# A change to a kernel

A Trainium2 kernel in raw Bass. Each change is traced through the code before it is run; then its result is given, and at the end why.

## The inputs

From the reference program:

~~~python
kernel_name = 'mk_seq_preln_d1_jaxref_r2_5c68e9'
_drawn_inputs = setup_inputs
def setup_inputs(seed: int=0):
    np.random.seed(seed)
    _w = jnp.asarray
    def _L0_attn_setup():
        import jax, jax.numpy as jnp
        import numpy as np
        import math
        B, N, E, D = (4, 4096, 512, 64)
        key = jax.random.key(seed)
        kx, kq, kk, kv, ko = jax.random.split(key, 5)
        x = jax.random.normal(kx, (B, N, E), dtype=jnp.float32)
        wq = jnp.sign(jax.random.normal(kq, (D, E), dtype=jnp.float32)) / math.sqrt(E)
        wk = jnp.sign(jax.random.normal(kk, (D, E), dtype=jnp.float32)) / math.sqrt(E)
        wv = jnp.sign(jax.random.normal(kv, (D, E), dtype=jnp.float32)) / math.sqrt(E)
        wo = jnp.sign(jax.random.normal(ko, (E, D), dtype=jnp.float32)) / math.sqrt(D)
        return {'x': x, 'wq': wq, 'wk': wk, 'wv': wv, 'wo': wo}
    _L0_attn_in = _L0_attn_setup()
    def _L0_ffn_setup():
        import jax, jax.numpy as jnp
        import numpy as np
        EPS = 1e-06
        SINKHORN_ITERS = 8
        def _sinkhorn(logits, num_iters=SINKHORN_ITERS, eps=EPS):
            t = jnp.log(jnp.clip(logits, eps, None))
            for _ in range(num_iters):
                t = t - jax.nn.logsumexp(t, axis=-2, keepdims=True)
                t = t - jax.nn.logsumexp(t, axis=-1, keepdims=True)
            return jnp.exp(t)
        key = jax.random.key(seed)
        k1, k2, k3 = jax.random.split(key, 3)
        b, n, d, e, h = (4, 2048, 512, 8, 1)
        x = jax.random.normal(k1, (b, n, d), dtype=jnp.float32)
        gate_w = jax.random.normal(k2, (h, d, e), dtype=jnp.float32) * d ** (-0.5)
        experts = jax.random.normal(k3, (e, d, d), dtype=jnp.float32) * d ** (-0.5)
        return {'x': x, 'gate_w': gate_w, 'experts': experts}
    _L0_ffn_in = _L0_ffn_setup()
    _d = {'L0_attn_x': _L0_attn_in['x'], 'L0_attn_wq': _L0_attn_in['wq'], 'L0_attn_wk': _L0_attn_in['wk'], 'L0_attn_wv': _L0_attn_in['wv'], 'L0_attn_wo': _L0_attn_in['wo'], 'L0_ffn_gate_w': _L0_ffn_in['gate_w'], 'L0_ffn_experts': _L0_ffn_in['experts']}
    _x0 = _d['L0_attn_x']
    _d['L0_attn_x'] = jax.random.normal(jax.random.fold_in(jax.random.key(seed), 1), (8, 4096, 512), dtype=_x0.dtype)
    del _x0
    return _d
def setup_inputs(seed=0):
    import zlib
    import numpy as np
    out = dict(_drawn_inputs(seed))
    spreads = {}
    factors = {'L0_ffn_gate_w': 32.529, 'L0_ffn_experts': 31.91}
    for name, (base, spread) in spreads.items():
        noise = np.random.default_rng([zlib.crc32(name.encode()), seed]).standard_normal(out[name].shape)
        drawn = base * np.exp(spread * noise) if base else spread * noise
        out[name] = jnp.asarray(drawn.astype(out[name].dtype))
    for name, factor in factors.items():
        out[name] = (out[name] * factor).astype(out[name].dtype)
    return out
~~~

## The kernel

This version passes the check below. Parts that the changes do not touch are left out, as marked.

~~~python
from contextlib import ExitStack
def linear_attention_moe_kernel(nc, x, wq, wk, wv, wo, gate_w, experts, out):
    import concourse.bass as bass
    from concourse import mybir
    F32, F16, I32 = mybir.dt.float32, mybir.dt.float16, mybir.dt.int32
    ALU, ACT, AX = mybir.AluOpType, mybir.ActivationFunctionType, mybir.AxisListType
    P = 128
    B, N, E = x.shape
    D = wq.shape[0]
    X = experts.shape[0]
    CH = E // P
    TB = N // P
    K = B * TB
    GT = 4
    GB = TB // GT
    NG = B * GB
    RING = GB + 4
    CAP = N // X
    LN_EPS, CLIP_EPS, ITERS = 1e-5, 1e-6, 8
    OUT_SCALE = (3.0 / D) ** 0.5
    SY, SW, SQ, SGATE, SLOG, SX = 64.0, 256.0, 64.0, 16.0, 1.0 / 16, 16.0
    NC = 3 * D + X
    RB = 6
    AHEAD = 8
    TILES = -(-(K + X) // (RB * AHEAD)) * RB * AHEAD
    TABLE = TILES + AHEAD
    WIN = CAP // P + 1
    WX = WIN * X
    HT = TB // 2
    EMPTY = float(1 << 20)
    ctx = ExitStack()
    with ctx:
        def sb(name, shape, dt):
            return ctx.enter_context(nc.sbuf_tensor(name, shape, dt))
        def pb(name, shape, dt):
            return ctx.enter_context(nc.psum_tensor(name, shape, dt))
        def sem(name):
            return ctx.enter_context(nc.semaphore(name))
        ROUNDS, BITS, BB = ITERS, 30, 6
        big = sb("big", [P, RING * GT * E], F32)
        xr = big[:, :].rearrange("p (l t e) -> p l t e", l=RING, t=GT)
        HE = X * CH * E // 2
        e_hi = big[:, 0:HE].bitcast(F16).rearrange("p (x c n) -> p x c n", x=X, c=CH)
        e_lo = big[:, HE:2 * HE].bitcast(F16).rearrange("p (x c n) -> p x c n", x=X, c=CH)
        half = 2 * HE
# ... lines 46 to 50 left out
        y0 = sb("y0", [P, GT, E], F32)
# ... lines 52 to 54 left out
        qkv = sb("qkv", [P, GT, 3, 2, D], F16)
# ... lines 56 to 59 left out
        en_half = sb("en_half", [P, D], F32)
        g_hi = sb("g_hi", [P, E + X], F16)
        g_lo = sb("g_lo", [P, E + X], F16)
        ident = sb("ident", [P, P], F32)
# ... lines 64 to 74 left out
        rs = sb("rs", [P, 2, GT], F32)
        nm = sb("nm", [P, GT], F32)
        nmr = sb("nmr", [P, 2, GT], F32)
        mhalf = sb("mhalf", [P, GT], F32)
        LG = max(K + TB, (2 * P + 6 * WX) * HT // (4 * X) + 1)
        lg = sb("lg", [P, LG, 2 * X], F32)
        bank = [pb(f"bank{i}", [P, 512], F32) for i in range(8)]
        p_xT, p_qkv, p_out, p_en, p_qT = bank[0:2], bank[2:4], bank[4:6], bank[6], bank[7]
# ... lines 83 to 87 left out
        gwc = sd[:, 5 * E:5 * E + CH * X].rearrange("p (c j) -> p c j", c=CH)
        inv_e = sb("inv_e", [P, P], F32)
        BX, KX = B * X, K * X
        gates = sb("gates", [P, KX], F32)
        work_a = sb("work_a", [P, KX], F32)
        work_b, work_c = qT_w[:, 0:KX], qT_w[:, KX:2 * KX]
        work_d = y0[:, :, :].rearrange("p i e -> p (i e)")[:, 0:KX]
        g_halves = gates[:, :].rearrange("p (b h t j) -> p h t b j", b=B, h=2, t=HT)
        g_order = work_a[:, :].rearrange("p (t h b j) -> p t h b j", t=HT, h=2, b=B)
        gT = y_w[0:2 * BX, 0:HT * P]
        sd0 = sb("sd0", [P, K + 2 * GT], F32)
        r1 = sb("r1", [P, K], F32)
        row = sb("row", [P, K], F32)
# ... lines 101 to 105 left out
        lo16 = sb("lo16", [P, K], F16)
        hi16 = sb("hi16", [P, K], F16)
        tok_a = sb("tok_a", [P, B], F32)
        tok_b = sb("tok_b", [P, TB], F16)
        part = sb("part", [P, BX], F32)
        inv = sb("inv", [P, BX], F32)
        HUGE = 2.0 ** 100
        pair = sb("pair", [P, P], F32)
        bits_f = sb("bits_f", [P, BITS + 1], F32)
        bits_i = sb("bits_i", [P, BITS + 1], I32)
        cand = sb("cand", [P, 1], I32)
        bits_2f = sb("bits_2f", [P, BITS], F32)
        bits_2 = sb("bits_2", [P, BITS], I32)
# ... lines 119 to 136 left out
        before = sb("before", [P, P], F32)
# ... lines 138 to 177 left out
        s_st = [sem(f"x1_stored{i}") for i in range(2)]
        s_bn = sem("x_stats_done")
        s_mv = sem("x_moments_done")
        s_pool = sem("pool_chain")
        s_rs = sem("x_rstd_done")
        s_y = sem("y_done")
        s_y3 = sem("y_done_of_a_groups_last_tile")
        s_y3x = sem("product_done_of_a_groups_last_tile")
        s_T = sem("y_transposed")
        s_hi = sem("y_high_part_done")
        s_lo = sem("y_rest_done")
        s_qkv = sem("qkv_done")
        s_qh = sem("qkv_high_part_done")
        s_ql = sem("qkv_rest_done")
        s_qt = sem("energy_and_qT_done")
        s_qc = sem("qT_copied")
        s_en = sem("energy_summed")
        s_eh1 = sem("half_of_energy_copied")
        s_ec = sem("energy_copied")
        s_g = sem("g_product_done")
        s_gh = sem("g_high_part_done")
        s_gl = sem("g_rest_done")
        s_o = sem("attention_out_done")
        s_x1 = sem("x1_done")
# ... lines 202 to 244 left out
            def __init__(self, eng, sem):
                self.eng, self.sem, self.n = eng, sem, 0
            def __call__(self, ins, rounds=0):
                self.n += 1
                ins.then_inc(self.sem, 1)
                self.eng.wait_ge(self.sem, rounds + self.n)
                self.eng.nop(nofuse=True)
        def by_tile(a):
            return a.rearrange("p (b t j) -> p b t j", b=B, j=X)
        def to_tiles(a):
            return a.rearrange("p (b j) -> p b j", b=B).unsqueeze(2).to_broadcast([P, B, TB, X])
        block = ctx.enter_context(nc.Block())
        @block.sync
        def _(sp):
            for m, w in enumerate((wq, wk, wv)):
                sp.dma_start(wall[:, m], w).then_inc(s_w, 16)
            for r in range(2):
                sp.dma_start(wod[:, :, r], wo.rearrange("(c p) d -> p c d", p=P)).then_inc(s_w, 16)
            sp.dma_start(gw, gate_w[0].rearrange("(c p) j -> p c j", p=P)).then_inc(s_w, 16)
            def load(L, i):
                sp.dma_start(xr[:, L % RING], x_v[L // GB, L % GB]).then_inc(s_ld[i], 16)
            def store(L, i):
                sp.wait_ge(s_x1, L * GT + GT + 2)
                sp.nop(nofuse=True)
                sp.dma_start(o_v[L // GB, L % GB], xr[:, L % RING]).then_inc(s_st[i], 16)
                sp.wait_ge(s_sq, L * GT + GT * 2)
                sp.nop(nofuse=True)
            load(0, 0)
            load(1, 1)
            sp.wait_ge(s_setup_pe, 5)
            sp.wait_ge(s_setup_v, 3)
            with sp.Fori(1, RING // 2) as j:
                for i in range(2):
                    sp.wait_ge(s_bn, (j * 2 + i - 1) * GT)
                    sp.nop(nofuse=True)
                    load(j * 2 + i, i)
            with sp.Fori(RING // 2, NG // 2) as j:
                for i in range(2):
                    store((j - RING // 2) * 2 + i, i)
                    sp.wait_ge(s_st[i], (j - RING // 2 + 1) * 16)
                    sp.nop(nofuse=True)
                    sp.wait_ge(s_bn, (j * 2 + i - 1) * GT)
                    sp.nop(nofuse=True)
                    load(j * 2 + i, i)
            for i in range(2):
                sp.wait_ge(s_bn, (NG - 1 + i) * GT)
                sp.nop(nofuse=True)
                sp.sem_inc(s_ld[i], 16)
            with sp.Fori((NG - RING) // 2, NG // 2) as j:
                for i in range(2):
                    store(j * 2 + i, i)
                    sp.wait_ge(s_st[i], (j + 1) * 16)
                    sp.nop(nofuse=True)
            sp.wait_ge(s_mv, (NG + 2) * GT)
            sp.wait_ge(s_y, (NG + 1) * (GT - 1))
            sp.wait_ge(s_y3, NG)
            ex_v = experts.rearrange("x (c p) n -> p x c n", p=P)
            sp.dma_start(e_f, ex_v[:, 0:X // 2]).then_inc(s_ex, 16)
            sp.wait_ge(s_el, X)
            sp.dma_start(e_f, ex_v[:, X // 2:X]).then_inc(s_ex, 16)
        @block.gpsimd
        def _(pool):
            count = [0]
            def link(ins):
                count[0] += 1
                ins.then_inc(s_pool, 1)
                pool.wait_ge(s_pool, count[0])
# ... lines 312 to 317 left out
                pool.affine_select(out=m[:, :], in_=m[:, :], compare_op=ALU.not_equal, fill=1.0, base=0,
                                   pattern=[[-1, P]], channel_multiplier=1).then_inc(s_const, 1)
            def rstd_of_group(L, h, first=False):
                pool.wait_ge(s_mv, (L + 1) * GT)
                pool.nop(nofuse=True)
                if not first:
                    pool.wait_ge(s_y, (L - 1) * (GT - 1))
                    pool.wait_ge(s_y3, L - 1)
                    pool.wait_ge(s_sd, L)
                    pool.nop(nofuse=True)
                ops = [
                    lambda: nc.gpsimd.tensor_scalar(vpe[:, :], mv[:, h, :, 1], LN_EPS, None, ALU.add),
                    lambda: nc.gpsimd.tensor_tensor(rstd[:, :], vpe[:, :], mhalf[:, :], ALU.pow),
                    lambda: nc.gpsimd.tensor_scalar(rs[:, h], rstd[:, :], SY, None, ALU.mult),
                    lambda: nc.gpsimd.tensor_scalar(nm[:, :], mv[:, h, :, 0], -1.0, None, ALU.mult),
                ]
                for n, op in enumerate(ops):
                    op().then_inc(s_pool, 1)
                    pool.wait_ge(s_pool, L * 4 + (count[0] + n + 1))
                    pool.nop(nofuse=True)
                nc.gpsimd.tensor_tensor(nmr[:, h], nm[:, :], rs[:, h], ALU.mult).then_inc(s_rs, 1)
                nc.gpsimd.tensor_tensor(sd0[:, bass.ts(L, GT)], vpe[:, :], rstd[:, :], ALU.mult).then_inc(s_sd, 1)
            def last_y(L, h, first=False):
                if not first:
                    pool.wait_ge(s_T, L * GT)
                pool.wait_ge(s_rs, L + 1)
                pool.nop(nofuse=True)
                i = GT - 1
                nc.gpsimd.tensor_tensor(y0[:, i], xr[:, L % RING, i], rs[:, h, i:i + 1].to_broadcast([P, E]),
                                        ALU.mult).then_inc(s_y3x, 1)
                pool.wait_ge(s_y3x, L + 1)
                pool.nop(nofuse=True)
                nc.gpsimd.tensor_tensor(y0[:, i], y0[:, i], nmr[:, h, i:i + 1].to_broadcast([P, E]),
                                        ALU.add).then_inc(s_y3, 1)
            def rstd1_of_group(M):
                pool.wait_ge(s_sq, (M + 2) * GT)
                pool.wait_ge(s_r1, M + 1)
                pool.nop(nofuse=True)
                nc.gpsimd.tensor_scalar(vpe1[:, :], ssq1[:, :], 1.0 / E, LN_EPS, ALU.mult, ALU.add).then_inc(s_pool1, 1)
                pool.wait_ge(s_pool1, M + 1)
                pool.nop(nofuse=True)
                nc.gpsimd.tensor_tensor(r1[:, bass.ts(M, GT)], vpe1[:, :], mhalf[:, :], ALU.pow).then_inc(s_r1, 1)
            nc.gpsimd.memset(one1[:, :], 1.0)
            nc.gpsimd.memset(ones1[:, :], 1.0)
            I = dict(allow_small_or_imprecise_dtypes=True)
# ... lines 363 to 391 left out
                               pattern=[[-1, P]], channel_multiplier=1).then_inc(s_const2, 1)
            pool.wait_ge(s_const2, 3)
            pool.affine_select(out=pair[:, :], in_=pair[:, :], compare_op=ALU.not_equal, fill=HUGE, base=-BX,
                               pattern=[[-1, P]], channel_multiplier=1).then_inc(s_const2, 1)
            pool.sem_inc(s_r1, 1)
            rstd_of_group(0, 0, True)
            last_y(0, 0, True)
            pool.wait_ge(s_sd, 1)
            rstd_of_group(1, 1, True)
            last_y(1, 1)
            with pool.Fori(1, GB // 2 + 1) as j:
                for h in range(2):
                    rstd_of_group(j * 2 + h, h)
                    last_y(j * 2 + h, h)
            with pool.Fori(GB // 2 + 1, NG // 2) as j:
                for h in range(2):
                    rstd_of_group(j * 2 + h, h)
                    rstd1_of_group(j * 2 + h - GB - 2)
                    last_y(j * 2 + h, h)
            for h in range(2):
                rstd_of_group(NG + h, h)
                rstd1_of_group(NG + h - GB - 2)
            with pool.Fori(NG - GB, NG) as M:
                rstd1_of_group(M)
            nc.gpsimd.iota(iota_l, [[1, P], [0, HT]], base=0, channel_multiplier=0, **I).then_inc(s_const2, 1)
            for j in range(X):
                pool.wait_ge(s_eh, j + 1)
                f = e_f[:, j % (X // 2)]
                nc.gpsimd.tensor_scalar(f, f, SX, None, ALU.mult).then_inc(s_el, 1)
                pool.wait_ge(s_el, 2 * j + 1)
                nc.gpsimd.tensor_tensor(e_lo[:, j], f, e_hi[:, j], ALU.subtract).then_inc(s_el, 1)
            pool.wait_ge(s_el, 2 * X)
            nc.gpsimd.memset(big[:, half:half + (AHEAD + 4) * E], 0.0).then_inc(s_zero, 1)
# ... lines 425 to 439 left out
            def scatter(i):
                pool.indirect_dma_start(rows, bass.IndirectOffsetOnAxis(ap=idx_s[:, i:i + 1], axis=0), yo[:, i], None,
                                        bounds_check=B * N - 1, oob_is_err=False).then_inc(s_sc[i], 16)
            for i in range(4):
                scatter(i)
            for i in range(2):
                pool.wait_ge(s_st[i], NG // 2 * 16)
            pool.wait_ge(s_table, 3)
            nq = pool.value_load(nq_i[0:1, 0:1], min_val=1, max_val=TILES // 4)
            def gather(j):
                pool.indirect_dma_start(xg[:, j], None, rows,
                                        bass.IndirectOffsetOnAxis(ap=idx_g[:, j:j + 1], axis=0),
                                        bounds_check=B * N - 1, oob_is_err=False).then_inc(s_ga[j], 16)
            def row_rstd(i, n):
                pool.wait_ge(s_fvar, n + 1)
                pool.nop(nofuse=True)
                nc.gpsimd.tensor_tensor(rstd[:, i:i + 1], vpe[:, i:i + 1], mhalf[:, 0:1], ALU.pow).then_inc(s_frs, 1)
# ... lines 457 to 490 left out
        def _(act):
            for h in range(2):
# ... lines 493 to 496 left out
                ins.then_inc(s_setup_a, 1)
            nc.scalar.activation(w_hi[:, :, 3 * D:NC], gw, ACT.Copy, scale=SGATE).then_inc(s_setup_a, 1)
            act.wait_ge(s_setup_pe, 3)
            nc.scalar.activation(woT[:, 0:E], bank[2][:, :], ACT.Copy).then_inc(s_setup_a, 1)
            act.wait_ge(s_setup_pe, 5)
            nc.scalar.activation(woT[:, E:E + X], bank[4][:, 0:X], ACT.Copy).then_inc(s_setup_a, 1)
            def energy(step):
                act.wait_ge(s_g, step)
                nc.scalar.activation(g_hi[:, 0:E], p_out[0][:, :], ACT.Copy, scale=OUT_SCALE / (SQ * SQ))
                nc.scalar.activation(g_hi[:, E:E + X], p_out[1][:, 0:X], ACT.Copy,
                                     scale=OUT_SCALE * SLOG / (SQ * SQ)).then_inc(s_gh, 1)
            def y(n, L, i, h):
                if i == 0:
                    act.wait_ge(s_rs, L + 1)
                    act.nop(nofuse=True)
                nc.scalar.activation(y0[:, i], xr[:, L % RING, i], ACT.Identity, bias=nmr[:, h, i:i + 1],
                                     scale=rs[:, h, i:i + 1]).then_inc(s_y, 1)
            def high(n, i):
                act.wait_ge(s_T, n + 1)
                nc.scalar.activation(y_hi[:, i], p_xT[i % 2][:, :], ACT.Copy).then_inc(s_hi, 1)
            def body(L, h, a1, a2, first=False):
                k = L * GT
                M = L - GB
                m = M * GT
                def square(i):
                    if a2:
                        if i == 0:
                            act.wait_ge(s_r1, M + 1)
                        act.wait_ge(s_nm1, M * 2 + i // 2 + 1)
                        act.nop(nofuse=True)
                        nc.scalar.activation(squares[:, i], xr[:, M % RING, i], ACT.Square, bias=nmean1[:, i:i + 1],
                                             accum_out=ssq1[:, i:i + 1]).then_inc(s_sq, 1)
                def qkv_high(i):
                    act.wait_ge(s_qkv, k + i + 1)
                    act.nop(nofuse=True)
                    w = slice(0 if a1 else X, 2 * X if a2 else X)
                    logits = nc.scalar.activation(lg[:, k + i, w], p_qkv[i % 2][:, 3 * D + w.start:3 * D + w.stop], ACT.Copy)
                    if not a1:
                        logits.then_inc(s_ql, 1)
                        return
                    nc.scalar.activation(qkv[:, i, :, 0, :], p_qkv[i % 2][:, 0:3 * D].rearrange("p (m d) -> p m d", m=3),
                                         ACT.Copy, scale=SQ / (SY * SW)).then_inc(s_qh, 1)
                def copy_qT(i):
                    act.wait_ge(s_qt, k + i + 1)
                    act.nop(nofuse=True)
                    nc.scalar.activation(qT[:, L % RING, i], p_qT16, ACT.Copy).then_inc(s_qc, 1)
                for i in range(GT):
                    if a1 and i > 0:
                        copy_qT(i - 1)
                    qkv_high(i)
                    if a1:
                        if not (first and i == 0):
                            high(k + i + 2, (i + 2) % GT)
                            if i > 0:
                                y(k + i + 3, L + 1, i - 1, (h + 1) % 2)
                    if i > 0:
                        square(i - 1)
                square(GT - 1)
                if a1:
                    copy_qT(GT - 1)
            act.sem_inc(s_sq, GT)
# ... lines 558 to 560 left out
            high(1, 1)
            with act.Fori(0, GB // 2) as g:
                for h in range(2):
                    body(g * 2 + h, h, True, False)
            with act.Fori(1, B) as step:
                high(step * TB + 2, 2)
                energy(step)
                for h in range(2):
                    body(step * GB + h, h, True, True, first=h == 0)
                with act.Fori(1, GB // 2) as g:
                    for h in range(2):
                        body(step * GB + g * 2 + h, h, True, True)
            energy(B)
            with act.Fori(0, GB) as g:
                body(g + B * GB, 0, False, True)
            for j in range(X):
                act.wait_ge(s_ex, 16 if j < X // 2 else 32)
                nc.scalar.activation(e_hi[:, j], e_f[:, j % (X // 2)], ACT.Copy, scale=SX).then_inc(s_eh, 1)
            act.wait_ge(s_gates, 1)
            for q in range(4):
# ... lines 581 to 584 left out
            for q in range(4):
                act.wait_ge(s_gt, q + 1)
                w = HT * P // 4
                nc.scalar.activation(gT[:, q * w:(q + 1) * w], bank[1 + q][0:2 * BX, 0:w], ACT.Copy).then_inc(s_gc, 1)
            with act.Fori(0, B) as b:
                for h in range(2):
                    act.wait_ge(s_eq, b * 2 + h + 1)
                    act.wait_ge(s_list, b * 2 + h + 1)
                    act.nop(nofuse=True)
                    nc.scalar.activation(oh_w[:, h, 0], eq_w[:, h], ACT.Copy, scale=tok_a[:, bass.ds(b, 1)]).then_inc(s_ea, 1)
                act.wait_ge(s_list, b * 2 + 4)
                act.nop(nofuse=True)
                nc.scalar.activation(win_list[0:2 * WX, bass.ds(b, 1)], bank[1][0:2 * WX, 0:P], ACT.Copy).then_inc(s_wl, 1)
            act.wait_ge(s_table, 3)
            nq = act.value_load(nq_i[0:1, 0:1], min_val=1, max_val=TILES // 4)
            def row_high(i, n):
                act.wait_ge(s_fT, n + 1)
                nc.scalar.activation(y_hi[:, i], p_xT[i % 2][:, :], ACT.Copy).then_inc(s_fhi, 1)
            nc.scalar.activation(idx_g[:, :], table[:, 0:AHEAD], ACT.Copy).then_inc(s_idx, 1)
            row_high(0, 0)
            row_high(1, 1)
# ... lines 606 to 627 left out
        def _(dve):
# ... lines 629 to 639 left out
            nc.vector.tensor_tensor(gwc, gw, bank[3][:, 0:X].unsqueeze(1).to_broadcast([P, CH, X]),
                                    ALU.subtract).then_inc(s_setup_v, 1)
            def x_stats(L, i, h):
                nc.vector.bn_stats(stats[:, h, i], xr[:, L % RING, i]).then_inc(s_bn, 1)
            def stats_ready(L, h):
                dve.wait_ge(s_ld[h], (L // 2 + 2) * 16)
                dve.wait_ge(s_rs, L + 1)
                dve.nop(nofuse=True)
            def x_moments(L, h):
                for i in range(GT):
                    dve.wait_ge(s_bn, L * GT + i + 1)
                    dve.nop(nofuse=True)
                    nc.vector.bn_aggr(mv[:, h, i], stats[:, h, i]).then_inc(s_mv, 1)
            def rest(n, i):
                dve.wait_ge(s_hi, n + 1)
                nc.vector.tensor_tensor(y_lo[:, i], p_xT[i % 2][:, :], y_hi[:, i], ALU.subtract).then_inc(s_lo, 1)
            def energy(step):
                dve.wait_ge(s_en, step)
                nc.vector.tensor_copy(en_half[:, :], p_en[:, 0:D]).then_inc(s_eh1, 1)
                dve.wait_ge(s_eh1, step)
                nc.vector.tensor_tensor(en[:, :, :], p_en[:, D:2 * D].unsqueeze(1).to_broadcast([P, 2, D]),
                                        en_half[:, :].unsqueeze(1).to_broadcast([P, 2, D]), ALU.add).then_inc(s_ec, 1)
            def g_rest(step):
                dve.wait_ge(s_gh, step)
                nc.vector.scalar_tensor_tensor(g_lo[:, 0:E], p_out[0][:, :], OUT_SCALE / (SQ * SQ), g_hi[:, 0:E],
                                               ALU.mult, ALU.subtract)
                nc.vector.scalar_tensor_tensor(g_lo[:, E:E + X], p_out[1][:, 0:X], OUT_SCALE * SLOG / (SQ * SQ),
                                               g_hi[:, E:E + X], ALU.mult, ALU.subtract).then_inc(s_gl, 1)
            def body(L, h, a1, a2, first=False):
                k = L * GT
                M = L - GB
                m = M * GT
                def qkv_rest(i):
                    if a1:
                        dve.wait_ge(s_qh, k + i + 1)
                        nc.vector.scalar_tensor_tensor(
                            qkv[:, i, :, 1, :], p_qkv[i % 2][:, 0:3 * D].rearrange("p (m d) -> p m d", m=3),
                            SQ / (SY * SW), qkv[:, i, :, 0, :], ALU.mult, ALU.subtract).then_inc(s_ql, 1)
                def add(i):
                    if a2:
                        dve.wait_ge(s_sq, m + i + 1)
                        dve.nop(nofuse=True)
                        dve.wait_ge(s_o, m + i + 1)
                        nc.vector.scalar_tensor_tensor(xr[:, M % RING, i], p_out[i % 2][:, :], 1.0 / SQ,
                                                       xr[:, M % RING, i], ALU.mult, ALU.add,
                                                       accum_out=sum1[:, i:i + 1]).then_inc(s_x1, 1)
                def means(i):
                    if a2:
                        dve.wait_ge(s_x1, m + i + 3)
                        nc.vector.tensor_scalar(nmean1[:, i - 1:i + 1], sum1[:, i - 1:i + 1], -1.0 / E, None,
                                                ALU.mult).then_inc(s_nm1, 1)
                for i in range(GT):
                    add(i)
                    if a1 and i == 0 and not first:
                        stats_ready(L, h)
                    if a1 and i < 2 and not first:
                        x_stats(L + 2, 2 * i, h)
                    qkv_rest(i)
                    if i % 2 == 1:
                        means(i)
                    if a1:
                        if i < 2 and not first:
                            x_stats(L + 2, 2 * i + 1, h)
                        if not (first and i == 0):
                            rest(k + i + 2, (i + 2) % GT)
                        if i == 2:
                            x_moments(L + 2, h)
# ... lines 707 to 728 left out
            energy(B)
            g_rest(B)
            with dve.Fori(0, GB) as g:
                body(g + B * GB, 0, False, True)
            chain = Chain(dve, s_dve)
            V = nc.vector
            A, Bw, Cw, Dw = work_a[:, :], work_b, work_c, work_d
            G = gates[:, :]
            def tiles(a):
                return a.rearrange("p (k j) -> p k j", j=X)
            def rows_(a):
                return a.unsqueeze(2).to_broadcast([P, K, X])
            def sums(a):
                return V.tensor_reduce(part[:, :].rearrange("p (b j) -> p b j", b=B),
                                       a.rearrange("p (b t j) -> p b j t", b=B, j=X), AX.X, ALU.add)
            total = bank[0][:, 0:BX]
            dve.wait_ge(s_sd, NG + 2)
            dve.wait_ge(s_ql, K + TB + 2)
            chain(V.tensor_tensor(tiles(A), lg[:, 0:K, 0:X], rows_(sd0[:, 0:K]), ALU.mult))
            chain(V.scalar_tensor_tensor(tiles(A), lg[:, TB:TB + K, X:2 * X], SY * SGATE / (SQ * SLOG), tiles(A),
                                         ALU.mult, ALU.add))
            dve.wait_ge(s_r1, NG + 1)
            chain(V.tensor_tensor(tiles(A), tiles(A), rows_(r1[:, :]), ALU.mult))
            chain(V.tensor_scalar(G, A, 1.0 / (SY * SGATE), CLIP_EPS, ALU.mult, ALU.max))
            SB = 4
            with dve.Fori(0, ROUNDS // SB) as r:
                n0 = chain.n
                for i in range(SB):
                    sums(G).then_inc(s_part, 1)
                    dve.wait_ge(s_sum, r * SB + i + 1)
                    chain(V.reciprocal(inv[:, :], total), r * 5 * SB)
                    chain(V.tensor_tensor(by_tile(G), by_tile(G), to_tiles(inv[:, :]), ALU.mult), r * 5 * SB)
# ... lines 761 to 779 left out
            with dve.Fori(0, BITS // BB) as r:
                n0 = chain.n
                for i in range(BB):
# ... lines 783 to 785 left out
                    chain(V.tensor_tensor(cand_down[:, :], cand[:, :], bits_2[:, b0], ALU.bitwise_xor), r * 2 * BB)
                    dve.wait_ge(s_tot, r * BB + i + 1)
                    dve.nop(nofuse=True)
                    chain(V.tensor_scalar(c_f, total1, cand_up[0:T2].bitcast(F32), cand_down[0:T2].bitcast(F32),
# ... lines 790 to 797 left out
            def by_row(a):
                return a.rearrange("p (b t j) -> p b j t", b=B, j=X)
            def rows3(a):
                return a.rearrange("p (b j t) -> p b j t", b=B, j=X)
            def rows2(a):
                return a.rearrange("p (r t) -> p r t", t=TB)
            def of_row(a):
                return a.unsqueeze(2).to_broadcast([P, BX, TB])
            def of_row3(a):
                return a.rearrange("p (b j) -> p b j", b=B).unsqueeze(3).to_broadcast([P, B, X, TB])
            def f16(a):
                b = a.bitcast(F16)
                return b[:, 0:KX], b[:, KX:2 * KX]
            def starts(scan):
                ends = rows2(scan)[:, :, TB - 1]
                V.tensor_copy(prev[:, 1:BX], ends[:, 0:BX - 1])
                chain(V.memset(prev[:, 0:1], 0.0))
                chain(V.tensor_tensor(part[:, :], ends, prev[:, :], ALU.subtract))
                V.engine_nop().then_inc(s_part, 1)
# ... lines 817 to 843 left out
            def xb(a):
                return a[:, :].rearrange("p (j b) -> p j b", j=X)
# ... lines 846 to 897 left out
            def row_stats(n, j, r):
                i = j % 4
                dve.wait_ge(s_ga[j], r * 16 + 16)
                dve.nop(nofuse=True)
                V.bn_stats(stats[:, 0, i], xg[:, j]).then_inc(s_fbn, 1)
                dve.wait_ge(s_fbn, n + 1)
                dve.nop(nofuse=True)
                V.bn_aggr(mv[:, 0, i], stats[:, 0, i]).then_inc(s_fmv, 1)
            def row_var(n, i):
                dve.wait_ge(s_fmv, n + 1)
                V.tensor_scalar(vpe[:, i:i + 1], mv[:, 0, i, 1:2], LN_EPS, SY ** -2, ALU.add, ALU.mult).then_inc(s_fvar, 1)
            def row_y(n, j):
                i = j % 4
                dve.wait_ge(s_frs, n + 1)
                V.tensor_scalar(y0[:, i], xg[:, j], mv[:, 0, i, 0:1], rstd[:, i:i + 1], ALU.subtract, ALU.mult).then_inc(s_fy, 1)
            def row_rest(i, n):
                dve.wait_ge(s_fhi, n + 1)
                V.tensor_tensor(y_lo[:, i], p_xT[i % 2][:, :], y_hi[:, i], ALU.subtract).then_inc(s_flo, 1)
            for i in range(4):
                row_stats(i, i, 0)
# ... lines 918 to 942 left out
                    dve.nop()
                dve.nop()
        @block.tensor
        def _(pe):
            pe.sem_inc(s_lo, 2)
            pe.sem_inc(s_ql, 2)
            pe.sem_inc(s_qc, 1)
            pe.sem_inc(s_x1, 2)
            pe.sem_inc(s_fin, 2)
            pe.wait_ge(s_const, 2)
            pe.wait_ge(s_w, 16 * 6)
            for h in range(2):
                for c in range(2):
# ... lines 956 to 972 left out
            def zero_energy(start):
                return nc.tensor.matmul(p_en[:, 0:P], zero16[:, :], zero16[:, :], start=start, stop=not start)
            def g_product(step):
                pe.wait_ge(s_ec, step)
                pe.wait_ge(s_x1, (step - 1) * TB + 2)
                en_w = en[:, :, :].rearrange("p r d -> p (r d)")
                nc.tensor.matmul(p_out[0][:, :], en_w, woT[:, 0:E], start=True, stop=True)
                nc.tensor.matmul(p_out[1][:, 0:X], en_w, woT[:, E:E + X], start=True, stop=True).then_inc(s_g, 1)
            def transpose(L, i):
                if i == GT - 1:
                    pe.wait_ge(s_y3, L + 1)
                else:
                    pe.wait_ge(s_y, L * (GT - 1) + i + 1)
                for c in range(CH):
                    ins = nc.tensor.transpose(p_xT[i % 2][:, c * P:(c + 1) * P], y0[:, i, c * P:(c + 1) * P],
                                              ident[:, :])
                ins.then_inc(s_T, 1)
            def attend(M, i):
                pe.wait_ge(s_x1, M * GT + i + 1)
                pe.nop(nofuse=True)
                for g, start in ((g_hi, True), (g_lo, False)):
                    ins = nc.tensor.matmul(p_out[i % 2][:, :], qT[:, M % RING, i], g[:, 0:E], start=start, stop=not start)
                ins.then_inc(s_o, 1)
            def project(k, i):
                pe.wait_ge(s_ql, k + i + 1)
                pe.nop(nofuse=True)
                pe.wait_ge(s_lo, k + i + 3)
                for c in range(CH):
                    f = slice(c * P, (c + 1) * P)
                    nc.tensor.matmul(p_qkv[i % 2][:, 0:NC], y_hi[:, i, f], w_hi[:, c], start=c == 0, stop=False)
                    nc.tensor.matmul(p_qkv[i % 2][:, 0:NC], y_hi[:, i, f], w_lo[:, c], start=False, stop=False)
                    ins = nc.tensor.matmul(p_qkv[i % 2][:, 0:NC], y_lo[:, i, f], w_hi[:, c], start=False, stop=c == CH - 1)
                return ins
            def body(L, a1, a2, first=False, last=False):
                k = L * GT
                M = L - GB
                def energy_and_qT(i):
                    if a1:
                        pe.wait_ge(s_ql, k + i + 3)
                        pe.wait_ge(s_qc, k + i + 1)
                        nc.tensor.transpose(p_qT16, qkv[:, i, 0].rearrange("p a d -> p (a d)"), ident16[:, :])
                        nc.tensor.matmul(p_en[:, 0:P], qkv[:, i, 2].rearrange("p a d -> p (a d)"),
                                         qkv[:, i, 1].rearrange("p a d -> p (a d)"), start=False,
                                         stop=False).then_inc(s_qt, 1)
                for i in range(GT):
                    if a1 and not (first and i < 2):
                        ins = project(k, i)
                    if not a1:
                        pe.wait_ge(s_ql, k + i + 1)
                        pe.nop(nofuse=True)
                    if a2:
                        for g, start in ((g_hi, True), (g_lo, False)):
                            ins = nc.tensor.matmul(p_qkv[i % 2][:, NC:NC + X], qT[:, M % RING, i], g[:, E:E + X],
                                                   start=start, stop=not start)
                    ins.then_inc(s_qkv, 1)
                    if a2 and not (last and i == GT - 1):
                        attend(M + (i + 1) // GT, (i + 1) % GT)
                    if i > 0:
                        energy_and_qT(i - 1)
                    if a1 and not (first and i == 0):
                        transpose(L + (i + 2) // GT, (i + 2) % GT)
                energy_and_qT(GT - 1)
            transpose(0, 0)
            transpose(0, 1)
            zero_energy(True)
            with pe.Fori(0, GB) as g:
                body(g, True, False)
            zero_energy(False).then_inc(s_en, 1)
            with pe.Fori(1, B) as step:
                pe.wait_ge(s_lo, step * TB + 3)
                pe.nop(nofuse=True)
                transpose(step * GB, 2)
                g_product(step)
                for i in range(2):
                    project(step * TB, i)
                pe.wait_ge(s_gl, step)
                zero_energy(True)
                attend(step * GB - GB, 0)
# ... lines 1051 to 1055 left out
                for h in range(2):
                    body(step * GB + GB - 2 + h, True, True, last=h == 1)
                zero_energy(False).then_inc(s_en, 1)
            g_product(B)
            pe.wait_ge(s_gl, B)
# ... lines 1061 to 1064 left out
            with pe.Fori(0, ROUNDS) as r:
                pe.wait_ge(s_part, r + 1)
                nc.tensor.matmul(bank[0][:, 0:BX], ones1[:, :], part[:, :], start=True, stop=True).then_inc(s_sum, 1)
            for t in range(HT):
                q, c = t // (HT // 4), t % (HT // 4)
                if c == 0:
                    pe.wait_ge(s_go, q + 1)
                ins = nc.tensor.transpose(bank[1 + q][0:2 * BX, c * P:(c + 1) * P], g_order[:, t].rearrange("p h b j -> p (h b j)"), ident[:, :])
                if c == HT // 4 - 1:
                    ins.then_inc(s_gt, 1)
            T2 = 2 * BX
            with pe.Fori(0, BITS + 1) as r:
                pe.wait_ge(s_cnt, r + 1)
                pe.nop(nofuse=True)
                nc.tensor.matmul(bank[5][0:T2, 0:1], pair[0:T2, 0:T2], cnt[0:T2], start=True, stop=True).then_inc(s_tot, 1)
            pe.wait_ge(s_cnt, BITS + 2)
            for a in range(2):
                ins = nc.tensor.transpose(bank[5][:, a * BX:(a + 1) * BX], spread[0:BX, a], ident[0:BX, 0:BX])
            ins.then_inc(s_tot, 1)
            pe.wait_ge(s_part, ROUNDS + 1)
            nc.tensor.matmul(bank[0][:, 0:BX], before[:, :], part[:, :], start=True, stop=True).then_inc(s_sum, 1)
            pe.wait_ge(s_part, ROUNDS + 2)
            nc.tensor.matmul(bank[0][:, 0:BX], before[:, :], part[:, :], start=True, stop=True)
            nc.tensor.matmul(bank[0][:, BX:2 * BX], ones1[:, :], part[:, :], start=True, stop=True).then_inc(s_sum, 1)
            pe.sem_inc(s_wl, 1)
            with pe.Fori(0, B) as b:
# ... lines 1091 to 1107 left out
            def row_transpose(i, n):
                pe.wait_ge(s_fy, n + 1)
                for c in range(CH):
                    ins = nc.tensor.transpose(p_xT[i % 2][:, c * P:(c + 1) * P], y0[:, i, c * P:(c + 1) * P], ident[:, :])
                ins.then_inc(s_fT, 1)
# ... lines 1113 to 1140 left out
_INS = ["L0_attn_x", "L0_attn_wq", "L0_attn_wk", "L0_attn_wv", "L0_attn_wo", "L0_ffn_gate_w", "L0_ffn_experts"]
def kernel(**inputs):
# ... lines 1143 to 1148 left out
    for name in _INS:
        a = _np.ascontiguousarray(inputs[name])
        arrays[f"in_{name}_dram"] = a
        args.append(nc.dram_tensor(f"in_{name}_dram", a.shape, _mybir.dt.from_np(a.dtype), kind="ExternalInput").ap())
    shape = inputs["L0_attn_x"].shape
    args.append(nc.dram_tensor("out_0_dram", shape, _mybir.dt.float32, kind="ExternalOutput").ap())
# ... lines 1155 to 1158 left out
~~~

## The check

Each version is built for the chip and then run in the instruction-level simulator with its race detector on. The run must end, and the outputs must be finite and agree with the reference within bounds. A version can fail by a data race, a semaphore race, a deadlock, NaN or inf, wrong values, a read of memory that it has not written, or a refusal by the build. The simulator fills memory that was never written with NaN and refuses most reads of bytes that still belong to an earlier tile. The race detector takes semaphore waits and drains, with what follows from them, as order. Queue order serves between TensorE's matmuls and transposes, except in the row-tile case below; on another engine it does not order a compute instruction's write after an earlier compute instruction's read, whatever the distance. It also counts as data races, when nothing orders them, two engines on one PSUM bank and 32-partition quadrant, reads included; two matmuls from different row tiles of one tiling mode into one bank and quadrant; and two Pool instructions in which different Q7 cores both read or both write the same 16 partitions, the cores being counted from each operand's start partition. A wait on an engine's compute instruction covers its earlier compute instructions. Most reads of SBUF or PSUM bytes last written under another tensor's name are refused, padding included.

## Change 1, to the kernel above

~~~diff
--- before.py
+++ after.py
@@ -27,6 +27,9 @@
     WIN = CAP // P + 1
     WX = WIN * X
     HT = TB // 2
+    ROUNDS, SB = ITERS, 4
+    BITS, BB = 30, 6
+    HUGE = 2.0 ** 100
     EMPTY = float(1 << 20)
     ctx = ExitStack()
     with ctx:
@@ -36,7 +39,6 @@
             return ctx.enter_context(nc.psum_tensor(name, shape, dt))
         def sem(name):
             return ctx.enter_context(nc.semaphore(name))
-        ROUNDS, BITS, BB = ITERS, 30, 6
         big = sb("big", [P, RING * GT * E], F32)
         xr = big[:, :].rearrange("p (l t e) -> p l t e", l=RING, t=GT)
         HE = X * CH * E // 2
@@ -91,7 +93,6 @@
         gates = sb("gates", [P, KX], F32)
         work_a = sb("work_a", [P, KX], F32)
         work_b, work_c = qT_w[:, 0:KX], qT_w[:, KX:2 * KX]
-        work_d = y0[:, :, :].rearrange("p i e -> p (i e)")[:, 0:KX]
         g_halves = gates[:, :].rearrange("p (b h t j) -> p h t b j", b=B, h=2, t=HT)
         g_order = work_a[:, :].rearrange("p (t h b j) -> p t h b j", t=HT, h=2, b=B)
         gT = y_w[0:2 * BX, 0:HT * P]
@@ -109,7 +110,6 @@
         tok_b = sb("tok_b", [P, TB], F16)
         part = sb("part", [P, BX], F32)
         inv = sb("inv", [P, BX], F32)
-        HUGE = 2.0 ** 100
         pair = sb("pair", [P, P], F32)
         bits_f = sb("bits_f", [P, BITS + 1], F32)
         bits_i = sb("bits_i", [P, BITS + 1], I32)
@@ -181,8 +181,6 @@
         s_pool = sem("pool_chain")
         s_rs = sem("x_rstd_done")
         s_y = sem("y_done")
-        s_y3 = sem("y_done_of_a_groups_last_tile")
-        s_y3x = sem("product_done_of_a_groups_last_tile")
         s_T = sem("y_transposed")
         s_hi = sem("y_high_part_done")
         s_lo = sem("y_rest_done")
@@ -192,7 +190,7 @@
         s_qt = sem("energy_and_qT_done")
         s_qc = sem("qT_copied")
         s_en = sem("energy_summed")
-        s_eh1 = sem("half_of_energy_copied")
+        s_half = sem("half_of_energy_copied")
         s_ec = sem("energy_copied")
         s_g = sem("g_product_done")
         s_gh = sem("g_high_part_done")
@@ -296,8 +294,7 @@
                     sp.wait_ge(s_st[i], (j + 1) * 16)
                     sp.nop(nofuse=True)
             sp.wait_ge(s_mv, (NG + 2) * GT)
-            sp.wait_ge(s_y, (NG + 1) * (GT - 1))
-            sp.wait_ge(s_y3, NG)
+            sp.wait_ge(s_y, K + 3)
             ex_v = experts.rearrange("x (c p) n -> p x c n", p=P)
             sp.dma_start(e_f, ex_v[:, 0:X // 2]).then_inc(s_ex, 16)
             sp.wait_ge(s_el, X)
@@ -321,8 +318,7 @@
                 pool.wait_ge(s_mv, (L + 1) * GT)
                 pool.nop(nofuse=True)
                 if not first:
-                    pool.wait_ge(s_y, (L - 1) * (GT - 1))
-                    pool.wait_ge(s_y3, L - 1)
+                    pool.wait_ge(s_y, (L - 1) * GT)
                     pool.wait_ge(s_sd, L)
                     pool.nop(nofuse=True)
                 ops = [
@@ -337,18 +333,6 @@
                     pool.nop(nofuse=True)
                 nc.gpsimd.tensor_tensor(nmr[:, h], nm[:, :], rs[:, h], ALU.mult).then_inc(s_rs, 1)
                 nc.gpsimd.tensor_tensor(sd0[:, bass.ts(L, GT)], vpe[:, :], rstd[:, :], ALU.mult).then_inc(s_sd, 1)
-            def last_y(L, h, first=False):
-                if not first:
-                    pool.wait_ge(s_T, L * GT)
-                pool.wait_ge(s_rs, L + 1)
-                pool.nop(nofuse=True)
-                i = GT - 1
-                nc.gpsimd.tensor_tensor(y0[:, i], xr[:, L % RING, i], rs[:, h, i:i + 1].to_broadcast([P, E]),
-                                        ALU.mult).then_inc(s_y3x, 1)
-                pool.wait_ge(s_y3x, L + 1)
-                pool.nop(nofuse=True)
-                nc.gpsimd.tensor_tensor(y0[:, i], y0[:, i], nmr[:, h, i:i + 1].to_broadcast([P, E]),
-                                        ALU.add).then_inc(s_y3, 1)
             def rstd1_of_group(M):
                 pool.wait_ge(s_sq, (M + 2) * GT)
                 pool.wait_ge(s_r1, M + 1)
@@ -395,22 +379,15 @@
                                pattern=[[-1, P]], channel_multiplier=1).then_inc(s_const2, 1)
             pool.sem_inc(s_r1, 1)
             rstd_of_group(0, 0, True)
-            last_y(0, 0, True)
             pool.wait_ge(s_sd, 1)
             rstd_of_group(1, 1, True)
-            last_y(1, 1)
             with pool.Fori(1, GB // 2 + 1) as j:
                 for h in range(2):
                     rstd_of_group(j * 2 + h, h)
-                    last_y(j * 2 + h, h)
-            with pool.Fori(GB // 2 + 1, NG // 2) as j:
+            with pool.Fori(GB // 2 + 1, NG // 2 + 1) as j:
                 for h in range(2):
                     rstd_of_group(j * 2 + h, h)
                     rstd1_of_group(j * 2 + h - GB - 2)
-                    last_y(j * 2 + h, h)
-            for h in range(2):
-                rstd_of_group(NG + h, h)
-                rstd1_of_group(NG + h - GB - 2)
             with pool.Fori(NG - GB, NG) as M:
                 rstd1_of_group(M)
             nc.gpsimd.iota(iota_l, [[1, P], [0, HT]], base=0, channel_multiplier=0, **I).then_inc(s_const2, 1)
@@ -528,12 +505,6 @@
                                              accum_out=ssq1[:, i:i + 1]).then_inc(s_sq, 1)
                 def qkv_high(i):
                     act.wait_ge(s_qkv, k + i + 1)
-                    act.nop(nofuse=True)
-                    w = slice(0 if a1 else X, 2 * X if a2 else X)
-                    logits = nc.scalar.activation(lg[:, k + i, w], p_qkv[i % 2][:, 3 * D + w.start:3 * D + w.stop], ACT.Copy)
-                    if not a1:
-                        logits.then_inc(s_ql, 1)
-                        return
                     nc.scalar.activation(qkv[:, i, :, 0, :], p_qkv[i % 2][:, 0:3 * D].rearrange("p (m d) -> p m d", m=3),
                                          ACT.Copy, scale=SQ / (SY * SW)).then_inc(s_qh, 1)
                 def copy_qT(i):
@@ -541,14 +512,13 @@
                     act.nop(nofuse=True)
                     nc.scalar.activation(qT[:, L % RING, i], p_qT16, ACT.Copy).then_inc(s_qc, 1)
                 for i in range(GT):
-                    if a1 and i > 0:
-                        copy_qT(i - 1)
-                    qkv_high(i)
                     if a1:
+                        if i > 0:
+                            copy_qT(i - 1)
+                        qkv_high(i)
                         if not (first and i == 0):
                             high(k + i + 2, (i + 2) % GT)
-                            if i > 0:
-                                y(k + i + 3, L + 1, i - 1, (h + 1) % 2)
+                            y(k + i + 3, L + (i + 3) // GT, (i + 3) % GT, (h + (i + 3) // GT) % 2)
                     if i > 0:
                         square(i - 1)
                 square(GT - 1)
@@ -564,6 +534,7 @@
                     body(g * 2 + h, h, True, False)
             with act.Fori(1, B) as step:
                 high(step * TB + 2, 2)
+                y(step * TB + 3, step * GB, 3, 0)
                 energy(step)
                 for h in range(2):
                     body(step * GB + h, h, True, True, first=h == 0)
@@ -655,8 +626,8 @@
                 nc.vector.tensor_tensor(y_lo[:, i], p_xT[i % 2][:, :], y_hi[:, i], ALU.subtract).then_inc(s_lo, 1)
             def energy(step):
                 dve.wait_ge(s_en, step)
-                nc.vector.tensor_copy(en_half[:, :], p_en[:, 0:D]).then_inc(s_eh1, 1)
-                dve.wait_ge(s_eh1, step)
+                nc.vector.tensor_copy(en_half[:, :], p_en[:, 0:D]).then_inc(s_half, 1)
+                dve.wait_ge(s_half, step)
                 nc.vector.tensor_tensor(en[:, :, :], p_en[:, D:2 * D].unsqueeze(1).to_broadcast([P, 2, D]),
                                         en_half[:, :].unsqueeze(1).to_broadcast([P, 2, D]), ALU.add).then_inc(s_ec, 1)
             def g_rest(step):
@@ -674,7 +645,13 @@
                         dve.wait_ge(s_qh, k + i + 1)
                         nc.vector.scalar_tensor_tensor(
                             qkv[:, i, :, 1, :], p_qkv[i % 2][:, 0:3 * D].rearrange("p (m d) -> p m d", m=3),
-                            SQ / (SY * SW), qkv[:, i, :, 0, :], ALU.mult, ALU.subtract).then_inc(s_ql, 1)
+                            SQ / (SY * SW), qkv[:, i, :, 0, :], ALU.mult, ALU.subtract)
+                        w = slice(0, 2 * X if a2 else X)
+                    else:
+                        dve.wait_ge(s_qkv, k + i + 1)
+                        dve.nop(nofuse=True)
+                        w = slice(X, 2 * X)
+                    nc.vector.tensor_copy(lg[:, k + i, w], p_qkv[i % 2][:, 3 * D + w.start:3 * D + w.stop]).then_inc(s_ql, 1)
                 def add(i):
                     if a2:
                         dve.wait_ge(s_sq, m + i + 1)
@@ -732,7 +709,7 @@
                 body(g + B * GB, 0, False, True)
             chain = Chain(dve, s_dve)
             V = nc.vector
-            A, Bw, Cw, Dw = work_a[:, :], work_b, work_c, work_d
+            A, Bw, Cw = work_a[:, :], work_b, work_c
             G = gates[:, :]
             def tiles(a):
                 return a.rearrange("p (k j) -> p k j", j=X)
@@ -743,14 +720,12 @@
                                        a.rearrange("p (b t j) -> p b j t", b=B, j=X), AX.X, ALU.add)
             total = bank[0][:, 0:BX]
             dve.wait_ge(s_sd, NG + 2)
-            dve.wait_ge(s_ql, K + TB + 2)
             chain(V.tensor_tensor(tiles(A), lg[:, 0:K, 0:X], rows_(sd0[:, 0:K]), ALU.mult))
             chain(V.scalar_tensor_tensor(tiles(A), lg[:, TB:TB + K, X:2 * X], SY * SGATE / (SQ * SLOG), tiles(A),
                                          ALU.mult, ALU.add))
             dve.wait_ge(s_r1, NG + 1)
             chain(V.tensor_tensor(tiles(A), tiles(A), rows_(r1[:, :]), ALU.mult))
             chain(V.tensor_scalar(G, A, 1.0 / (SY * SGATE), CLIP_EPS, ALU.mult, ALU.max))
-            SB = 4
             with dve.Fori(0, ROUNDS // SB) as r:
                 n0 = chain.n
                 for i in range(SB):
@@ -978,11 +953,8 @@
                 en_w = en[:, :, :].rearrange("p r d -> p (r d)")
                 nc.tensor.matmul(p_out[0][:, :], en_w, woT[:, 0:E], start=True, stop=True)
                 nc.tensor.matmul(p_out[1][:, 0:X], en_w, woT[:, E:E + X], start=True, stop=True).then_inc(s_g, 1)
-            def transpose(L, i):
-                if i == GT - 1:
-                    pe.wait_ge(s_y3, L + 1)
-                else:
-                    pe.wait_ge(s_y, L * (GT - 1) + i + 1)
+            def transpose(n, i):
+                pe.wait_ge(s_y, n + 1)
                 for c in range(CH):
                     ins = nc.tensor.transpose(p_xT[i % 2][:, c * P:(c + 1) * P], y0[:, i, c * P:(c + 1) * P],
                                               ident[:, :])
@@ -1030,10 +1002,10 @@
                     if i > 0:
                         energy_and_qT(i - 1)
                     if a1 and not (first and i == 0):
-                        transpose(L + (i + 2) // GT, (i + 2) % GT)
+                        transpose(k + i + 2, (i + 2) % GT)
                 energy_and_qT(GT - 1)
             transpose(0, 0)
-            transpose(0, 1)
+            transpose(1, 1)
             zero_energy(True)
             with pe.Fori(0, GB) as g:
                 body(g, True, False)
@@ -1041,7 +1013,7 @@
             with pe.Fori(1, B) as step:
                 pe.wait_ge(s_lo, step * TB + 3)
                 pe.nop(nofuse=True)
-                transpose(step * GB, 2)
+                transpose(step * TB + 2, 2)
                 g_product(step)
                 for i in range(2):
                     project(step * TB, i)
@@ -1069,7 +1041,8 @@
                 q, c = t // (HT // 4), t % (HT // 4)
                 if c == 0:
                     pe.wait_ge(s_go, q + 1)
-                ins = nc.tensor.transpose(bank[1 + q][0:2 * BX, c * P:(c + 1) * P], g_order[:, t].rearrange("p h b j -> p (h b j)"), ident[:, :])
+                ins = nc.tensor.transpose(bank[1 + q][0:2 * BX, c * P:(c + 1) * P],
+                                          g_order[:, t].rearrange("p h b j -> p (h b j)"), ident[:, :])
                 if c == HT // 4 - 1:
                     ins.then_inc(s_gt, 1)
             T2 = 2 * BX
~~~

### Trace

1. The hunks in order, with B=8, TB=32, K=256, GT=4, GB=8, NG=64, RING=12, X=8, NC=200:
- Constants: `ROUNDS, SB, BITS, BB, HUGE` move to the top; `work_d` goes.
- Semaphores: `s_y3` and `s_y3x` go; `s_eh1` becomes `s_half`.
- SP: the wait before the `e_f` DMA becomes `s_y >= K + 3`.
- Pool: `rstd_of_group` waits `s_y >= (L-1)*GT`; `last_y` and its calls go; the loop runs to `NG // 2 + 1`.
- ACT: the logits copy leaves `qkv_high`, which now runs only under `a1`; `y` is called for every tile, once more at each step start.
- DVE: `qkv_rest` gains a `tensor_copy` from `p_qkv` to `lg`, carrying `s_ql`; `Dw` and the wait `s_ql >= K + TB + 2` go.
- PE: `transpose(n, i)` waits `s_y >= n + 1`; its callers pass tile numbers; one line is rewrapped.

2. Do the constants keep their values and precede use? `ROUNDS = ITERS` follows the line defining `ITERS`. `SB` is 4 as before. The later uses `bits_f`, `pair` and the rounds loop see the same numbers. Any use of `Dw` or `work_d` would lie in lines left out (partly left out: kernel); the printed lines show none.

3. The `y` counts. ACT's lines before `high(1, 1)` are left out. The old SP bound `(NG + 1) * (GT - 1)` = 195, with 3 increments in each of 64 bodies, leaves 3 from there: tiles 0, 1, 2. An `a1` body now makes 4: i=0 gives tile k+3, with `(i + 3) // GT` = 0, so group L, slot 3, parity h. For i=1, 2, 3 it gives group L+1, slots 0, 1, 2, parity h+1. A body with `first` skips i=0, and `y(step * TB + 3, step * GB, 3, 0)` replaces it; step*8 is even, so parity 0 fits. The total is 3 + 256 = 259 = K+3, SP's bound exactly.

4. Can ACT and PE wait on each other? At the start ACT makes tiles 0 to 2, and PE transposes 0 and 1. Body 0, i=0: PE projects 0 and transposes 2, needing `s_y >= 3`, already met. ACT takes `s_qkv >= 1`, `high(2)`, then y(3). PE i=1 transposes 3, needing 4, just supplied. In general PE at i needs y(k+i+2), issued by ACT at i-1 after `high(k+i+1)`, whose transpose PE issued at its own i-1. At step 1 the last body has issued y(34); PE's `transpose(34, 2)` needs 35 and has it. ACT then does `high(34)`, y(35), `energy(1)`. PE in the first body skips i=0 and at i=1 transposes 35, needing 36. No cycle arises. In body 63 at i=3 PE transposes 257, needing 258, from ACT's i=2.

5. Is `y0` overwritten while PE still reads it? y(k+i+3) reuses the slot of tile k+i-1. ACT has just passed `act.wait_ge(s_T, n + 1)` with n=k+i+2, so the transpose of k+i-1 is complete. At the step start `high(step*TB+2)` gives the same cover for slot 3.

6. Are `rs` and `nmr` safe with a later reader? Group L overwrites parity L%2, last read by group L-2, whose tiles end at 4(L-1)-1. The wait `s_y >= (L-1)*GT` counts exactly those. For L=2 it needs 4: tile 3, body 0 i=0. For L=65 it needs 256: tile 255, body 63 i=0. In the other direction, y of group L+1 slot 0 in body L needs `rstd_of_group(L+1)`, which needs tile 4L-1, made in body L-1 at i=0, and moments of L+1 from DVE body L-1. Slot 3 has no `s_rs` wait of its own, but slot 0 of the same group took it earlier on ACT's in-order stream.

7. The Pool loop: j=32 gives groups 64 and 65 with `rstd1_of_group` 54 and 55, the same pairs as the removed tail. The last `Fori` continues with 56. `vpe` reuse without `last_y`: group 1 follows `wait_ge(s_sd, 1)`, and later groups wait `s_sd >= L`. The `s_pool` numbers `L*4 + ...` never counted the removed operations.

8. Waits removed with `last_y`: could slot reuse of `xr` race with ACT's tile-3 read? DVE's add to group M waits `s_o`, which PE posts eight groups after its transpose waited that tile's `s_y`. SP's reload waits for the store, behind `s_x1`. The last y calls read slot 64%12 = 4, holding group 52, updated in body 60; only writers that follow the `e_f` load remain, and SP waits for 259. Pool's later writes follow `rstd1_of_group(63)`, waiting `s_sq >= 260`, which is after all ACT body work.

9. The moved logits copy: can DVE meet ACT or PE in a `p_qkv` bank? With `a1`, DVE waits `s_qh`, so ACT's read is finished; the copy follows on DVE. PE reuses the bank after `s_ql >= k+i+1`; with the initial 2 that means tile k+i-2 is copied. The increment now sits on the copy, and a wait on it covers the earlier `scalar_tensor_tensor`, so energy matmuls still see `qkv` low parts. In the tail ACT reads no `p_qkv`; DVE waits `s_qkv >= k+i+1`. Columns 192 to 208 (192 to 200 without `a2`, 200 to 208 in the tail) are written before that increment. One PSUM input and a float32 SBUF output are legal on VectorE. ACT's `qkv_high` now has a fixed address, and a direct wait there has the form of `high`.

10. Does the tail still progress? At i, PE needs tile k+i-2 copied; DVE's `add(i)` needs the `attend` PE issued one step earlier, then `qkv_rest(i)` needs this step's `s_qkv`. PE's next attend asks `s_x1 >= m+i+2`, which with the initial 2 is tile m+i-1. ACT's squares need means, which follow that copy on DVE; neither copy nor PE's tail matmul waits on the squares of the same group. It advances.

11. The removed `dve.wait_ge(s_ql, K + TB + 2)` is the sharpest question: the Trainium skill's VectorE page warns that a same-engine read after write is not made safe by DRAIN. The first closing operation reads `lg[:, 0:K, 0:X]`, tiles 0 to 255. The copy of 255 raises `s_ql` to 258, which PE awaits at k=256, i=1 before raising `s_qkv` to 258, awaited by DVE. That is ordered. The second reads `lg[:, TB:TB + K, X:2 * X]`, up to tile 287, the last copy. Its own increment is not awaited. Yet the first operation goes through `chain`, which does `ins.then_inc` and `wait_ge` on that later DVE instruction, and such a wait covers the earlier copy. The first operation itself touches neither columns 8 to 15 nor tiles above 255. The order holds.

12. Are all read `lg` bytes written? Columns 0 to 7 of tiles 0 to 255 come from `a1` bodies; columns 8 to 15 of tiles 32 to 287 come from `a2` bodies, including the tail's `slice(X, 2 * X)`. Unwritten corners are not read. The scale was 1 in the old copy, so values match.

13. Weighing: no fault was found in counts, slots, banks or values. The riskiest access is the second closing read of `lg` for tile 287, closed by the `chain` wait of the operation before it. What remains is unseen uses of removed names in omitted lines. The forecast is a pass.

Verdict before the run: it passes the check (chance of passing: 91 in 100).

### Result

The version passed the check.

## Why change 1 passed

A near version failed with a data race:

~~~text
PsumBankConflict: PSUM bank conflict (core 0): DVE READ(bank2) and the earlier Activation READ(bank2) both use PSUM bank 2, partitions 0-31, and nothing orders them: the earlier instruction is Activation instruction #14 and engine DVE is only synchronized with Activation instructions through #13.
Prior Instruction I-1266 : ACT Activation out=[dt.float32@lg_set:R[Activation_tmp_1264][[4608, 128], [1, 8]]] in=[dt.float32@bank2_set+192:[[512, 128], [1, 8]], 0, 1, 0] func=ActivationFunctionType.Copy  update:S[logit_parts_copied]++1
[cut]
~~~

From that version to this one (the hunks that bear on the fault; 18 others are left out):

~~~diff
--- before.py
+++ after.py
@@ -190,9 +188,8 @@
         s_qh = sem("qkv_high_part_done")
         s_ql = sem("qkv_rest_done")
-        s_lg = sem("logit_parts_copied")
         s_qt = sem("energy_and_qT_done")
         s_qc = sem("qT_copied")
         s_en = sem("energy_summed")
-        s_eh1 = sem("half_of_energy_copied")
+        s_half = sem("half_of_energy_copied")
         s_ec = sem("energy_copied")
         s_g = sem("g_product_done")
@@ -530,11 +506,6 @@
                 def qkv_high(i):
                     act.wait_ge(s_qkv, k + i + 1)
-                    act.nop(nofuse=True)
-                    if a1:
-                        nc.scalar.activation(qkv[:, i, :, 0, :], p_qkv[i % 2][:, 0:3 * D].rearrange("p (m d) -> p m d", m=3),
-                                             ACT.Copy, scale=SQ / (SY * SW)).then_inc(s_qh, 1)
-                    w = slice(0 if a1 else X, 2 * X if a2 else X)
-                    nc.scalar.activation(lg[:, k + i, w], p_qkv[i % 2][:, 3 * D + w.start:3 * D + w.stop],
-                                         ACT.Copy).then_inc(s_lg, 1)
+                    nc.scalar.activation(qkv[:, i, :, 0, :], p_qkv[i % 2][:, 0:3 * D].rearrange("p (m d) -> p m d", m=3),
+                                         ACT.Copy, scale=SQ / (SY * SW)).then_inc(s_qh, 1)
                 def copy_qT(i):
                     act.wait_ge(s_qt, k + i + 1)
@@ -675,5 +646,11 @@
                         nc.vector.scalar_tensor_tensor(
                             qkv[:, i, :, 1, :], p_qkv[i % 2][:, 0:3 * D].rearrange("p (m d) -> p m d", m=3),
-                            SQ / (SY * SW), qkv[:, i, :, 0, :], ALU.mult, ALU.subtract).then_inc(s_ql, 1)
+                            SQ / (SY * SW), qkv[:, i, :, 0, :], ALU.mult, ALU.subtract)
+                        w = slice(0, 2 * X if a2 else X)
+                    else:
+                        dve.wait_ge(s_qkv, k + i + 1)
+                        dve.nop(nofuse=True)
+                        w = slice(X, 2 * X)
+                    nc.vector.tensor_copy(lg[:, k + i, w], p_qkv[i % 2][:, 3 * D + w.start:3 * D + w.stop]).then_inc(s_ql, 1)
                 def add(i):
                     if a2:
@@ -744,5 +721,4 @@
             total = bank[0][:, 0:BX]
             dve.wait_ge(s_sd, NG + 2)
-            dve.wait_ge(s_lg, K + TB + 2)
             chain(V.tensor_tensor(tiles(A), lg[:, 0:K, 0:X], rows_(sd0[:, 0:K]), ALU.mult))
             chain(V.scalar_tensor_tensor(tiles(A), lg[:, TB:TB + K, X:2 * X], SY * SGATE / (SQ * SLOG), tiles(A),
@@ -947,5 +922,4 @@
             pe.sem_inc(s_lo, 2)
             pe.sem_inc(s_ql, 2)
-            pe.sem_inc(s_lg, 2)
             pe.sem_inc(s_qc, 1)
             pe.sem_inc(s_x1, 2)
@@ -997,5 +968,4 @@
             def project(k, i):
                 pe.wait_ge(s_ql, k + i + 1)
-                pe.wait_ge(s_lg, k + i + 1)
                 pe.nop(nofuse=True)
                 pe.wait_ge(s_lo, k + i + 3)
@@ -1021,5 +991,5 @@
                         ins = project(k, i)
                     if not a1:
-                        pe.wait_ge(s_lg, k + i + 1)
+                        pe.wait_ge(s_ql, k + i + 1)
                         pe.nop(nofuse=True)
                     if a2:
~~~

Both ACT and DVE work on `p_qkv`, and two readers of one PSUM bank and quadrant already conflict. The check states this rule, and the Trainium skill's PSUM page supports it: ScalarE read with VectorE read collides on trn2.

In the near version, `qkv_high` issued the `qkv` copy carrying `s_qh`, then a second read of the bank for `lg` carrying `s_lg`. DVE waited only on `s_qh` before its own read. `s_lg` was awaited by PE and, at the end, by `dve.wait_ge(s_lg, K + TB + 2)`.

The message matches: I-1266 reads `bank2_set+192`, which is column 3*D, and updates `logit_parts_copied`. DVE is synchronized only through Activation #13, likely the `qkv` copy, while the logits copy is #14.

Here ACT's sole `p_qkv` read in the body carries `s_qh`, so `dve.wait_ge(s_qh, k + i + 1)` leaves no ACT read open. DVE copies the logits itself, and `s_ql` on that last read lets PE reuse the bank. The kernel before the change was protected by order: its logits copy came before the `s_qh` instruction, and a wait on an engine's compute instruction covers its earlier compute instructions.

The trace in hindsight. The forecast was right. Step 9 decided it: "With `a1`, DVE waits `s_qh`, so ACT's read is finished", with `s_ql` moved to the final read. One clause of step 6 is too general: where body L-1 is the first of a step it skips i=0, and tile 4L-1 comes from `y(step * TB + 3, step * GB, 3, 0)` instead; the order still holds. Recounts agree: 3 + 256 = 259 = K + 3 for `s_y`; `s_sq` ends at 4 + 256 = 260; the copy of tile 255 brings `s_ql` to 258.

Step 3 infers the three opening `y` calls from the old bound, because those ACT lines are left out. Step 2 leaves open whether omitted lines use `Dw` or `work_d`. The pass settles both for the simulator, along with step 11's doubt about the dropped `s_ql` wait.

To carry over. When a PSUM read moves between ACT and DVE, or changes place within ACT, check that the semaphore the other engine awaits sits on the last read of that bank or on a later compute instruction of the same engine, or that the order follows from other waits or drains. A bank conflict needs no write.
